# Turned samples of the deformable convolution: one two-bank PSUM tensor and one hand-over per tap in place of two groups

A Trainium2 kernel in raw Bass, reviewed for correctness before it was run.

## The reference

~~~python
import numpy as np
import jax
import jax.numpy as jnp
def _softmax(x, axis=-1):
    return jax.nn.softmax(x, axis=axis)
def _gelu(x):
    return jax.nn.gelu(x, approximate=True)
def _silu(x):
    return jax.nn.silu(x)
def _sigmoid(x):
    return jax.nn.sigmoid(x)
def _layernorm(x, axis=-1, eps=1e-5):
    m = jnp.mean(x, axis=axis, keepdims=True)
    v = jnp.var(x, axis=axis, keepdims=True)
    return (x - m) / jnp.sqrt(v + eps)
def _scatter_add(tgt, idx, src, axis=0):
    return tgt.at[idx].add(src)
def _segment_sum(src, seg, n):
    return jax.ops.segment_sum(src, seg, n)
kernel_name = 'mk_conv_seq_d1_conv_nchw128_33be1f'
def setup_inputs(seed: int = 0):
    np.random.seed(seed)
    _w = jnp.asarray
    def _rec_inputs():
        import jax
        import jax.numpy as jnp
        _gk = jax.random.key(seed)
        x = -0.0006128 + 1 * jax.random.normal(jax.random.fold_in(_gk, 1), (4, 128, 80, 80), jnp.float32)
        return x
    x = _rec_inputs()
    def _L0_conv_setup():
        import jax, jax.numpy as jnp
        import numpy as np
        EPS = 1e-05
        def _conv(x, w, pad=1):
            return jax.lax.conv_general_dilated(x, w, window_strides=(1, 1), padding=[(pad, pad), (pad, pad)], dimension_numbers=('NCHW', 'OIHW', 'NCHW'))
        def _bn(x, g, b, m, v):
            inv = g / jnp.sqrt(v + EPS)
            return x * inv[None, :, None, None] + (b - m * inv)[None, :, None, None]
        def _deform_conv(x, offset, w):
            B, C, H, W = x.shape
            K = 9
            off = offset.reshape(B, K, 2, H, W)
            dy, dx = (off[:, :, 0], off[:, :, 1])
            ky = (jnp.arange(K) // 3).astype(x.dtype)[:, None, None]
            kx = (jnp.arange(K) % 3).astype(x.dtype)[:, None, None]
            hh = jnp.arange(H, dtype=x.dtype)[:, None]
            ww = jnp.arange(W, dtype=x.dtype)[None, :]
            py = dy + (hh - 1.0 + ky)
            px = dx + (ww - 1.0 + kx)
            y0 = jnp.floor(py)
            x0 = jnp.floor(px)
            ty = py - y0
            tx = px - x0
            y0i = y0.astype(jnp.int32)
            x0i = x0.astype(jnp.int32)
            x_flat = x.reshape(B, C, H * W)
            def corner(yi, xi, wgt):
                valid = (yi >= 0) & (yi < H) & (xi >= 0) & (xi < W)
                idx = jnp.clip(yi, 0, H - 1) * W + jnp.clip(xi, 0, W - 1)
                g = jax.vmap(lambda xf, i: xf[:, i.reshape(-1)])(x_flat, idx)
                g = g.reshape(B, C, K, H, W)
                return g * (wgt * valid.astype(x.dtype))[:, None]
            s = corner(y0i, x0i, (1 - ty) * (1 - tx)) + corner(y0i, x0i + 1, (1 - ty) * tx) + corner(y0i + 1, x0i, ty * (1 - tx)) + corner(y0i + 1, x0i + 1, ty * tx)
            wr = w.reshape(w.shape[0], C, K)
            return jnp.einsum('bckhw,ock->bohw', s, wr)
        key = jax.random.key(seed)
        ks = jax.random.split(key, 16)
        B, C, H, W = (4, 128, 80, 80)
        Cp = 128
        sc = (2.0 / (C * 9)) ** 0.5
        inp = {'x': jax.random.normal(ks[0], (B, C, H, W), jnp.float32), 'w_normal': jax.random.normal(ks[1], (Cp, C, 3, 3), jnp.float32) * sc, 'w_offx': jax.random.normal(ks[2], (9, C, 3, 3), jnp.float32) * 0.01, 'w_offy': jax.random.normal(ks[3], (9, C, 3, 3), jnp.float32) * 0.01, 'w_dx': jax.random.normal(ks[4], (Cp, C, 3, 3), jnp.float32) * sc, 'w_dy': jax.random.normal(ks[5], (Cp, C, 3, 3), jnp.float32) * sc, 'w_fusion': jax.random.normal(ks[6], (Cp, 3 * Cp, 3, 3), jnp.float32) * (2.0 / (3 * Cp * 9)) ** 0.5, 'bn1_g': jnp.ones((Cp,), jnp.float32), 'bn1_b': jnp.zeros((Cp,), jnp.float32), 'bn1_m': jax.random.normal(ks[7], (Cp,), jnp.float32) * 0.1, 'bn1_v': jax.random.uniform(ks[8], (Cp,), jnp.float32) + 0.5, 'w_conv2': jax.random.normal(ks[9], (Cp, Cp, 3, 3), jnp.float32) * (2.0 / (Cp * 9)) ** 0.5, 'bn2_g': jnp.ones((Cp,), jnp.float32), 'bn2_b': jnp.zeros((Cp,), jnp.float32), 'bn2_m': jax.random.normal(ks[10], (Cp,), jnp.float32) * 0.1, 'bn2_v': jax.random.uniform(ks[11], (Cp,), jnp.float32) + 0.5}
        return inp
    _L0_conv_all = _L0_conv_setup()
    _L0_conv_in = {k: v for k, v in _L0_conv_all.items() if k in ('w_normal', 'w_offx', 'w_offy', 'w_dx', 'w_dy', 'w_fusion', 'bn1_g', 'bn1_b', 'bn1_m', 'bn1_v', 'w_conv2', 'bn2_g', 'bn2_b', 'bn2_m', 'bn2_v', )}
    del _L0_conv_all
    return {
        "x": x,
        "L0_conv_w_normal": _L0_conv_in["w_normal"],
        "L0_conv_w_offx": _L0_conv_in["w_offx"],
        "L0_conv_w_offy": _L0_conv_in["w_offy"],
        "L0_conv_w_dx": _L0_conv_in["w_dx"],
        "L0_conv_w_dy": _L0_conv_in["w_dy"],
        "L0_conv_w_fusion": _L0_conv_in["w_fusion"],
        "L0_conv_bn1_g": _L0_conv_in["bn1_g"],
        "L0_conv_bn1_b": _L0_conv_in["bn1_b"],
        "L0_conv_bn1_m": _L0_conv_in["bn1_m"],
        "L0_conv_bn1_v": _L0_conv_in["bn1_v"],
        "L0_conv_w_conv2": _L0_conv_in["w_conv2"],
        "L0_conv_bn2_g": _L0_conv_in["bn2_g"],
        "L0_conv_bn2_b": _L0_conv_in["bn2_b"],
        "L0_conv_bn2_m": _L0_conv_in["bn2_m"],
        "L0_conv_bn2_v": _L0_conv_in["bn2_v"],
    }
def reference(x, L0_conv_w_normal, L0_conv_w_offx, L0_conv_w_offy, L0_conv_w_dx, L0_conv_w_dy, L0_conv_w_fusion, L0_conv_bn1_g, L0_conv_bn1_b, L0_conv_bn1_m, L0_conv_bn1_v, L0_conv_w_conv2, L0_conv_bn2_g, L0_conv_bn2_b, L0_conv_bn2_m, L0_conv_bn2_v):
    import jax
    import jax.numpy as jnp
    def _L0_conv_ref(x, w_normal, w_offx, w_offy, w_dx, w_dy, w_fusion, bn1_g, bn1_b, bn1_m, bn1_v, w_conv2, bn2_g, bn2_b, bn2_m, bn2_v):
        import jax, jax.numpy as jnp
        import numpy as np
        EPS = 1e-05
        def _conv(x, w, pad=1):
            return jax.lax.conv_general_dilated(x, w, window_strides=(1, 1), padding=[(pad, pad), (pad, pad)], dimension_numbers=('NCHW', 'OIHW', 'NCHW'))
        def _bn(x, g, b, m, v):
            inv = g / jnp.sqrt(v + EPS)
            return x * inv[None, :, None, None] + (b - m * inv)[None, :, None, None]
        def _deform_conv(x, offset, w):
            B, C, H, W = x.shape
            K = 9
            off = offset.reshape(B, K, 2, H, W)
            dy, dx = (off[:, :, 0], off[:, :, 1])
            ky = (jnp.arange(K) // 3).astype(x.dtype)[:, None, None]
            kx = (jnp.arange(K) % 3).astype(x.dtype)[:, None, None]
            hh = jnp.arange(H, dtype=x.dtype)[:, None]
            ww = jnp.arange(W, dtype=x.dtype)[None, :]
            py = dy + (hh - 1.0 + ky)
            px = dx + (ww - 1.0 + kx)
            y0 = jnp.floor(py)
            x0 = jnp.floor(px)
            ty = py - y0
            tx = px - x0
            y0i = y0.astype(jnp.int32)
            x0i = x0.astype(jnp.int32)
            x_flat = x.reshape(B, C, H * W)
            def corner(yi, xi, wgt):
                valid = (yi >= 0) & (yi < H) & (xi >= 0) & (xi < W)
                idx = jnp.clip(yi, 0, H - 1) * W + jnp.clip(xi, 0, W - 1)
                g = jax.vmap(lambda xf, i: xf[:, i.reshape(-1)])(x_flat, idx)
                g = g.reshape(B, C, K, H, W)
                return g * (wgt * valid.astype(x.dtype))[:, None]
            s = corner(y0i, x0i, (1 - ty) * (1 - tx)) + corner(y0i, x0i + 1, (1 - ty) * tx) + corner(y0i + 1, x0i, ty * (1 - tx)) + corner(y0i + 1, x0i + 1, ty * tx)
            wr = w.reshape(w.shape[0], C, K)
            return jnp.einsum('bckhw,ock->bohw', s, wr)
        out_normal = _conv(x, w_normal)
        offset = jnp.concatenate([_conv(x, w_offx), _conv(x, w_offy)], axis=1)
        out_x = _deform_conv(x, offset, w_dx)
        out_y = _deform_conv(x, offset, w_dy)
        out = _conv(jnp.concatenate([out_normal, out_x, out_y], axis=1), w_fusion)
        out = jax.nn.relu(_bn(out, bn1_g, bn1_b, bn1_m, bn1_v))
        out = _bn(_conv(out, w_conv2), bn2_g, bn2_b, bn2_m, bn2_v)
        return jax.nn.relu(out + x)
    def _gn(v, G=32, eps=1e-5):
        B_, C_, H_, W_ = v.shape
        g = v.reshape(B_, G, C_ // G, H_, W_)
        m = jnp.mean(g, axis=(2, 3, 4), keepdims=True)
        s = jnp.var(g, axis=(2, 3, 4), keepdims=True)
        return ((g - m) / jnp.sqrt(s + eps)).reshape(v.shape)
    def _ln_c(v, eps=1e-6):
        m = jnp.mean(v, axis=1, keepdims=True)
        s = jnp.var(v, axis=1, keepdims=True)
        return (v - m) / jnp.sqrt(s + eps)
    def _ln_t(v, eps=1e-5):
        m = jnp.mean(v, axis=-1, keepdims=True)
        s = jnp.var(v, axis=-1, keepdims=True)
        return (v - m) / jnp.sqrt(s + eps)
    def _to_tokens(v):
        B_, C_, H_, W_ = v.shape
        return v.reshape(B_, C_, H_ * W_).transpose(0, 2, 1)
    def _from_tokens(t, like):
        B_, C_, H_, W_ = like.shape
        return t.transpose(0, 2, 1).reshape(B_, C_, H_, W_)
    x = _L0_conv_ref(x, L0_conv_w_normal, L0_conv_w_offx, L0_conv_w_offy, L0_conv_w_dx, L0_conv_w_dy, L0_conv_w_fusion, L0_conv_bn1_g, L0_conv_bn1_b, L0_conv_bn1_m, L0_conv_bn1_v, L0_conv_w_conv2, L0_conv_bn2_g, L0_conv_bn2_b, L0_conv_bn2_m, L0_conv_bn2_v)
    return x
_drawn_inputs = setup_inputs
def setup_inputs(seed=0):
    import zlib
    import numpy as np
    out = dict(_drawn_inputs(seed))
    spreads = {'L0_conv_bn1_g': (1.0, 0.2),
     'L0_conv_bn1_b': (0.0, 0.1),
     'L0_conv_bn2_g': (1.0, 0.2),
     'L0_conv_bn2_b': (0.0, 0.1)}
    factors = {}
    for name, (base, spread) in spreads.items():
        noise = np.random.default_rng([zlib.crc32(name.encode()), seed]).standard_normal(out[name].shape)
        drawn = base * np.exp(spread * noise) if base else spread * noise
        out[name] = jnp.asarray(drawn.astype(out[name].dtype))
    for name, factor in factors.items():
        out[name] = (out[name] * factor).astype(out[name].dtype)
    return out
~~~

## The kernel before

This version passed the check below.

~~~python
from contextlib import ExitStack
import numpy as np
import concourse.bass as bass
from concourse import mybir
F32 = mybir.dt.float32
F32R = mybir.dt.float32r
I32 = mybir.dt.int32
ALU = mybir.AluOpType
ACT = mybir.ActivationFunctionType
B, C, H, W = 4, 128, 80, 80
TAPS = 9
EPS = 1e-5
ROWS = 8
STRIPS = H // ROWS
NS = B * STRIPS
PIX = ROWS * W
TILES = PIX // 128
HALF = PIX // 2
HR = ROWS // 2
PITCH = W + 2
SLOT_ROWS = ROWS + 2
SLOT = SLOT_ROWS * PITCH
LEAD = 2
CELLS = 6912
PART = 768
PARTS = CELLS // PART
FLAT = B * CELLS + 2 * PART
CELL = 4 * C
assert (H + 2 * LEAD - 1) * PITCH + 1 <= CELLS and CELLS % PART == 0
NORMAL, DEFX, DEFY, FUSE, SECOND = 0, 9, 18, 27, 54
NW = 63
OFFC = 2 * TAPS
WCOLS = NW * C + TAPS * OFFC
CHUNKS = [(0, TAPS * OFFC + DEFX * C)] + [(TAPS * OFFC + g * C, TAPS * OFFC + (g + 18) * C) for g in (DEFX, FUSE, FUSE + 18)]
assert CHUNKS[-1][1] == WCOLS
GSLOTS = 15
PER = TILES * TAPS
STEPS = NS + 4
SLICES = [
    [("C", 0, 0, 9), ("C", 1, 0, 2)],
    [("C", 1, 2, 9), ("O", 0, 0, 3)],
    [("O", 1, 0, 3), ("F", 0, 0, 8)],
    [("F", 0, 8, 19)],
    [("F", 0, 19, 27), ("F", 1, 0, 3)],
    [("F", 1, 3, 14)],
    [("F", 1, 14, 25)],
    [("F", 1, 25, 27), ("N", 0, 0, 9)],
    [("N", 1, 0, 9)],
]
GROUPS = {"O": 3, "F": 27, "N": 9, "C": 9}
FIRST_SLICES = [
    [("O", 0, 0, 3), ("O", 1, 0, 3)],
    [("F", 0, 0, 7)],
    [("F", 0, 7, 16)],
    [("F", 0, 16, 25)],
    [("F", 0, 25, 27), ("F", 1, 0, 7)],
    [("F", 1, 7, 16)],
    [("F", 1, 16, 25)],
    [("F", 1, 25, 27), ("N", 0, 0, 7)],
    [("N", 0, 7, 9), ("N", 1, 0, 9)],
]
FIRST_STEPS = 4
WEIGHTS_AT = {1: {7: 2}, 2: {1: 3}}
def done(slices):
    return [[(j, h) for j, h, a, b in s if b == GROUPS[j]] for s in slices]
BN_STEPS = 9
NIDX = 10
NCONST = 128 + 2 * TILES * TAPS + 4 * (STEPS + 1)
class Flags:
    def __init__(self, i=None, table=True):
        mid = i is None
        self.strip = mid or i < NS
        self.nxt = mid or i + 1 < NS
        self.load = mid or i + 2 < NS
        self.top = mid or 1 <= i < NS
        self.bot = mid or 1 <= i <= NS
        self.fuse = mid or 2 <= i < NS + 2
        self.mtop = mid or 3 <= i < NS + 2
        self.mbot = mid or 3 <= i <= NS + 2
        self.resid = mid or 3 <= i < NS + 3
        self.second = mid or 4 <= i < NS + 4
        first = not mid and i < FIRST_STEPS
        self.slices = FIRST_SLICES if first else SLICES
        self.done = done(self.slices)
        self.turn = 2 if first else 3
        self.weights = {} if mid else WEIGHTS_AT.get(i, {})
        self.table = table if mid else i < (B - 1) * PARTS
    def has(self, job):
        return {"O": self.nxt, "F": self.fuse, "N": self.strip, "C": self.second}[job]
def run_steps(eng, step, table=None):
    def loop(first, last, with_table):
        with eng.Fori(first, last, 2) as i:
            for par in range(2):
                step(i + par, par, Flags(table=with_table))
    def straight(first, last):
        for i in range(first, last):
            step(i, i % 2, Flags(i))
    straight(0, 6)
    if table is None:
        loop(6, NS - 2, False)
    else:
        loop(6, table - 1, True)
        straight(table - 1, table + 1)
        loop(table + 1, NS - 2, False)
    straight(NS - 2, STEPS)
def at_least(eng, sem, value):
    if isinstance(value, int) and value <= 0:
        return
    eng.wait_ge(sem, value)
def deform_block(nc, x, xflat, xpix, weights, bn, const, out):
    ctx = ExitStack()
    with ctx:
        def sb(name, shape, dt=F32):
            return ctx.enter_context(nc.sbuf_tensor(name, shape, dt))
        def sem(name):
            return ctx.enter_context(nc.semaphore(name))
        table = nc.dram_tensor("cell_table", (B * CELLS, CELL), F32).ap()
        w_hi = sb("w_hi", [128, WCOLS], F32R)
        taps_hi = w_hi[:, TAPS * OFFC:WCOLS]
        w_lo = sb("w_lo", [128, NW * C], F32R)
        w_off = sb("w_off", [128, 3, 2, 4, 32], F32R)
        bnp = sb("bnp", [128, 8])
        scale1 = sb("scale1", [128, 4])
        var, root, rec = (sb(n, [128, 2]) for n in ("var", "root", "rec"))
        cst = sb("cst", [128, NCONST])
        ident = cst[:, 0:128]
        base_y = cst[:, 128:128 + PER].rearrange("p (j k) -> p j k", k=TAPS)
        base_x = cst[:, 128 + PER:128 + 2 * PER].rearrange("p (j k) -> p j k", k=TAPS)
        per_strip = 128 + 2 * PER
        x_raw = sb("x_raw", [128, SLOT])
        x_hi = sb("x_hi", [128, 2, SLOT_ROWS, PITCH], F32R)
        x_lo = sb("x_lo", [128, 2, SLOT_ROWS, PITCH], F32R)
        feat = sb("feat", [128, 2, 6, SLOT_ROWS, PITCH], F32R)
        mid = sb("mid", [128, 2, 2, SLOT_ROWS, PITCH], F32R)
        late = sb("late", [128, 18 * C])
        resid = late[:, 0:2 * PIX].rearrange("p (a n) -> p a n", n=PIX)
        mid_f = late[:, 2 * PIX:3 * PIX].rearrange("p (a n) -> p a n", n=HALF)
        off_c = sb("off_c", [96, PIX])
        off_s = sb("off_s", [128, TILES, 3, OFFC])
        off_f = sb("off_f", [128, TILES, OFFC])
        pos = sb("pos", [128, 2, TILES, TAPS])
        cell_i = sb("cell_i", [128, 2, TILES, TAPS], I32)
        cell_f = sb("cell_f", [128, 2, TILES, TAPS])
        above = sb("above", [128, 2, TILES, TAPS])
        wgt = sb("wgt", [128, 2, 2, 2, TILES, TAPS])
        index = sb("index", [128, 2, TILES, TAPS], I32)
        cells = sb("cells", [128, GSLOTS, CELL])
        mixed = sb("mixed", [128, 2, TILES, 2 * C])
        samp = sb("samp", [128, 2, TILES, C])
        samp_hi = sb("samp_hi", [128, 2, PIX], F32R)
        samp_lo = sb("samp_lo", [128, 2, PIX], F32R)
        def bank(name):
            return ctx.enter_context(nc.psum_tensor(name, [128, 512], F32))
        acc = [bank(f"acc{n}") for n in range(4)]
        turned = [bank(f"turned{n}") for n in range(2)]
        work = [bank(f"work{n}") for n in range(2)]
        TG = [(0, 3), (3, 5)]
        w_in = [sem(f"w_in{n}") for n in range(len(CHUNKS))]
        cst_in = sem("cst_in")
        bn_in = sem("bn_in")
        w_hi_done, w_lo_done = sem("w_hi_done"), sem("w_lo_done")
        zeroed = sem("zeroed")
        off_zero = sem("off_zero")
        bn_step, root_done = sem("bn_step"), sem("root_done")
        x_in, x_hi_done, x_lo_done = sem("x_in"), sem("x_hi_done"), sem("x_lo_done")
        first_table, table_part = sem("first_table"), sem("table_part")
        o_done, o_out = sem("o_done"), sem("o_out")
        p_done, p_out = sem("p_done"), sem("p_out")
        idx_step, idx_ready = sem("idx_step"), sem("idx_ready")
        cells_in = [sem(f"cells_in{n}") for n in range(GSLOTS)]
        slot_taken = sem("slot_taken")
        upper_done, mixed_done = sem("upper_done"), sem("mixed_done")
        left_done, samp_done = sem("left_done"), sem("samp_done")
        samp_turned = sem("samp_turned")
        samp_hi_done, samp_lo_done = sem("samp_hi_done"), sem("samp_lo_done")
        tap_done = sem("tap_done")
        acc_hi_done, acc_lo_done = sem("acc_hi_done"), sem("acc_lo_done")
        n_done, n_hi_done, n_lo_done = sem("n_done"), sem("n_hi_done"), sem("n_lo_done")
        top_done, bot_done = sem("top_done"), sem("bot_done")
        f_done, f_out, mid_hi_done, mid_lo_done = sem("f_done"), sem("f_out"), sem("mid_hi_done"), sem("mid_lo_done")
        mtop_done, mbot_done = sem("mtop_done"), sem("mbot_done")
        c_done, c_out = sem("c_done"), sem("c_out")
        resid_in = [sem("resid_in0"), sem("resid_in1")]
        out_ready = sem("out_ready")
        out_stored = [sem("out_stored0"), sem("out_stored1")]
        def strip_const(c, n):
            return cst[:, bass.ds(per_strip + n + 4 * c, 1)] if not isinstance(c, int) else \
                cst[:, per_strip + 4 * c + n:per_strip + 4 * c + n + 1]
        def stage(n):
            a, b = CHUNKS[n]
            if n == 0:
                return cells[:, :, :].rearrange("p a b -> p (a b)")[:, a:b]
            return late[:]
        block = ctx.enter_context(nc.Block())
        @block.sync
        def _(eng):
            def load_x(c):
                start = c * (ROWS * PITCH) + c // STRIPS * (CELLS - H * PITCH) + (1 + PITCH * (LEAD - 1))
                at_least(eng, x_lo_done, c)
                eng.dma_start(x_raw[:], xflat[:, bass.ds(start, SLOT)]).then_inc(x_in, 16)
            def fill(first, n, sem_):
                for row in range(2):
                    src = xpix[bass.ds(first + row * PITCH, n), :]
                    pairs = bass.AP(tensor=src.tensor, offset=src.offset, ap=[[C, n], [1, 2 * C]])
                    eng.dma_start(table[bass.ds(first, n), row * 2 * C:(row + 1) * 2 * C], pairs).then_inc(sem_, 16)
            def load_weights(n):
                a, b = CHUNKS[n]
                eng.dma_start(stage(n), weights[:, a:b]).then_inc(w_in[n], 16)
            load_weights(0)
            load_x(0)
            eng.dma_start(cst[:], const).then_inc(cst_in, 16)
            eng.dma_start(bnp[:], bn).then_inc(bn_in, 16)
            fill(0, CELLS, first_table)
            load_weights(1)
            load_x(1)
            def step(i, par, fl):
                if isinstance(i, int) and i == 0:
                    eng.wait_ge(samp_done, PER // 3)
                if fl.load:
                    load_x(i + 2)
                if isinstance(i, int) and i == 1:
                    eng.wait_ge(w_lo_done, 2)
                    load_weights(2)
                    eng.wait_ge(w_lo_done, 3)
                    load_weights(3)
                if fl.resid:
                    s = i - 3
                    slot = 1 - par
                    if isinstance(i, int) and s == 0:
                        eng.wait_ge(w_lo_done, 4)
                    at_least(eng, out_stored[slot], 16 * (s // 2) if isinstance(s, int) else 8 * (s - slot))
                    eng.dma_start(resid[:, slot], x[:, bass.ds(s * PIX, PIX)]).then_inc(resid_in[slot], 16)
                if fl.table:
                    at_least(eng, table_part, 32 * i)
                    fill(CELLS + i * PART, PART, table_part)
                if fl.second:
                    s = i - 4
                    at_least(eng, out_ready, 2 * s + 2)
                    eng.dma_start(out[:, bass.ds(s * PIX, PIX)], resid[:, par]).then_inc(out_stored[par], 16)
            run_steps(eng, step, table=(B - 1) * PARTS)
            for par in range(2):
                eng.wait_ge(out_stored[par], 16 * (NS // 2))
            eng.wait_ge(table_part, 32 * (B - 1) * PARTS)
        @block.gpsimd
        def _(eng):
            eng.memset(feat[:].bitcast(F32), 0.0).then_inc(zeroed, 1)
            eng.memset(mid[:].bitcast(F32), 0.0).then_inc(zeroed, 1)
            def gather(c, par, b):
                at_least(eng, idx_ready, c + 1)
                for q in range(PER):
                    k, j, g = q // TILES, q % TILES, q % GSLOTS
                    at_least(eng, mixed_done, PER * c + q - GSLOTS + 1)
                    if not isinstance(c, int):
                        eng.sem_inc(slot_taken, 1)
                    eng.indirect_dma_start(
                        out=cells[:, g, :], out_offset=None, in_=table[0:(b + 1) * CELLS, :],
                        in_offset=bass.IndirectOffsetOnAxis(ap=index[:, par, j, k:k + 1], axis=0),
                    ).then_inc(cells_in[g], 16)
            eng.wait_ge(w_hi_done, 1)
            eng.wait_ge(w_lo_done, 1)
            for b in range(B):
                if b == 0:
                    eng.wait_ge(first_table, 32)
                else:
                    eng.wait_ge(table_part, 32 * PARTS * b)
                first = b * STRIPS
                if b == 0:
                    for c in range(2):
                        gather(c, c, b)
                    first = 2
                with eng.Fori(first, (b + 1) * STRIPS, 2) as c:
                    for par in range(2):
                        gather(c + par, par, b)
        @block.tensor
        def _(eng):
            def wcol(base, n):
                return slice((base + n) * C, (base + n + 1) * C)
            def offsets(par, half):
                for n in range(9):
                    ky, (w, part) = n // 3, ((0, x_hi), (1, x_hi), (0, x_lo))[n % 3]
                    rows = slice(half * HR + ky, half * HR + ky + HR)
                    ins = eng.matmul(work[half][:, 0:HR * PITCH], w_off[:, ky, w].rearrange("p g n -> p (g n)"),
                                     part[:, par, rows, :], start=(n == 0), stop=(n == 8), skip_group_check=True)
                ins.then_inc(o_done, 1)
            def turn_offsets():
                for j in range(TILES):
                    ins = eng.transpose(work[1][:, j * 96:(j + 1) * 96], off_c[:, j * 128:(j + 1) * 128],
                                        ident[0:96, 0:96])
                ins.then_inc(p_done, 1)
            def three(dst, w, hi, lo, start, stop):
                eng.matmul(dst, taps_hi[:, w], hi, start=start, stop=False, skip_group_check=True)
                eng.matmul(dst, taps_hi[:, w], lo, start=False, stop=False, skip_group_check=True)
                return eng.matmul(dst, w_lo[:, w], hi, start=False, stop=stop, skip_group_check=True)
            def conv(job, half, a, b, par):
                for n in range(a, b):
                    g, k = n // TAPS, n % TAPS
                    rows = slice(half * HR + k // 3, half * HR + k // 3 + HR)
                    cols = slice(k % 3, k % 3 + W)
                    if job == "F":
                        hi, lo, base = feat[:, par, 2 * g, rows, cols], feat[:, par, 2 * g + 1, rows, cols], FUSE
                    elif job == "N":
                        hi, lo, base = x_hi[:, par, rows, cols], x_lo[:, par, rows, cols], NORMAL
                    else:
                        hi, lo, base = mid[:, par, 0, rows, cols], mid[:, par, 1, rows, cols], SECOND
                    ins = three(work[half][:, 0:HALF], wcol(base, n), hi, lo, n == 0, n == GROUPS[job] - 1)
                if b == GROUPS[job]:
                    ins.then_inc({"F": f_done, "N": n_done, "C": c_done}[job], 1)
            def turn_samples(T, tp):
                for g, (a, b) in enumerate(TG):
                    at_least(eng, samp_done, TILES * T + b)
                    at_least(eng, samp_lo_done, 2 * T - 1 + g)
                    for j in range(a, b):
                        ins = eng.transpose(turned[g][:, (j - a) * 128:(j - a + 1) * 128], samp[:, tp, j, :], ident)
                    ins.then_inc(samp_turned, 1)
            def deform_tap(T, tp, k):
                at_least(eng, samp_lo_done, 2 * T + 2)
                for d, base in enumerate((DEFX, DEFY)):
                    for half in range(2):
                        px = slice(half * HALF, (half + 1) * HALF)
                        ins = three(acc[2 * d + half][:, 0:HALF], wcol(base, k), samp_hi[:, tp, px],
                                    samp_lo[:, tp, px], k == 0, k == TAPS - 1)
                ins.then_inc(tap_done, 1)
            eng.wait_ge(cst_in, 16)
            eng.wait_ge(w_lo_done, 1)
            eng.wait_ge(x_lo_done, 1)
            offsets(0, 0)
            offsets(0, 1)
            eng.wait_ge(o_out, 2)
            turn_offsets()
            eng.wait_ge(w_lo_done, 2)
            turn_samples(0, 0)
            def step(i, par, fl):
                early = isinstance(i, int) and i < 4
                for k in range(TAPS):
                    T = i * TAPS + k
                    tp = (par + k) % 2
                    if k == fl.turn and fl.nxt:
                        at_least(eng, o_out, 2 * (i + 1) + 2)
                    if fl.strip and (k < TAPS - 1 or fl.nxt):
                        turn_samples(T + 1, 1 - tp)
                    if k == fl.turn and fl.nxt:
                        turn_offsets()
                    for job, half, a, b in fl.slices[k]:
                        if not fl.has(job):
                            continue
                        if a == 0 and job == "C":
                            if half == 0:
                                at_least(eng, mtop_done, i - 4)
                                at_least(eng, mbot_done, i - 3)
                            if not isinstance(i, int) or i - 1 < NS:
                                at_least(eng, n_lo_done, 2 * (i - 1) + half + 1)
                            elif i - 3 < NS:
                                at_least(eng, f_out, 2 * (i - 3) + half + 1)
                            else:
                                at_least(eng, c_out, 2 * (i - 5) + half + 1)
                        if a == 0 and job == "O":
                            if half == 0:
                                at_least(eng, x_lo_done, i + 2)
                            if not early:
                                at_least(eng, c_out, 2 * (i - 4) + half + 1)
                            elif i:
                                at_least(eng, n_lo_done, 2 * (i - 1) + half + 1)
                            else:
                                at_least(eng, p_out, 1)
                        if a == 0 and job == "F":
                            if isinstance(i, int) and i == 2 and half == 0:
                                eng.wait_ge(w_lo_done, 3)
                            if half == 0:
                                at_least(eng, top_done, i - 2)
                                at_least(eng, bot_done, i - 1)
                            if not fl.nxt:
                                at_least(eng, c_out, 2 * (i - 4) + half + 1)
                            elif half == 0:
                                at_least(eng, o_out, 2 * (i + 1) + 1)
                            else:
                                at_least(eng, p_out, i + 2)
                        if isinstance(i, int) and i == 2 and job == "F" and half == 0 and b > 18 >= a:
                            eng.wait_ge(w_lo_done, 4)
                        if a == 0 and job == "N":
                            if not early or i >= 2:
                                at_least(eng, f_out, 2 * (i - 2) + half + 1)
                            elif half == 0:
                                at_least(eng, o_out, 2 * (i + 1) + 1)
                            else:
                                at_least(eng, p_out, i + 2)
                        if job == "O":
                            offsets(1 - par, half)
                        else:
                            conv(job, half, a, b, par)
                    if fl.strip:
                        if k == 0:
                            at_least(eng, acc_lo_done, 4 * i)
                        deform_tap(T, tp, k)
            run_steps(eng, step)
        @block.scalar
        def _(eng):
            def copy(dst, src, scale=None):
                if scale is None:
                    return eng.activation(dst, src, ACT.Copy)
                return eng.activation(dst, src, ACT.Copy, scale=scale)
            def x_high(c, par):
                at_least(eng, x_in, 16 * c + 16)
                at_least(eng, n_done, 2 * (c - 2) + 2)
                copy(x_hi[:, par].rearrange("p r w -> p (r w)"), x_raw[:]).then_inc(x_hi_done, 1)
            def off_evac(s, half):
                at_least(eng, o_done, 2 * s + half + 1)
                if half == 0:
                    at_least(eng, p_done, s)
                for kx in range(3):
                    g = slice(32 * kx, 32 * kx + 32)
                    ins = copy(off_c[g, half * HALF:(half + 1) * HALF].rearrange("p (r w) -> p r w", w=W),
                               work[half][g, 0:HR * PITCH].rearrange("p (r w) -> p r w", w=PITCH)[:, :, kx:kx + W])
                ins.then_inc(o_out, 1)
            def turned_evac(s):
                at_least(eng, p_done, s + 1)
                at_least(eng, idx_step, NIDX * (s - 1) + 2)
                copy(off_s[:], work[1][:, 0:TILES * 96].rearrange("p (j g n) -> p j g n", g=3, n=32)[:, :, :, 0:OFFC])\
                    .then_inc(p_out, 1)
            def upper(T, c, k, par, tp):
                at_least(eng, samp_done, TILES * (T - 1))
                for j in range(TILES):
                    g, n = (k * TILES + j) % GSLOTS, (k * TILES + j) // GSLOTS + 1
                    at_least(eng, cells_in[g], (PER // GSLOTS * 16) * c + 16 * n)
                    copy(mixed[:, tp, j], cells[:, g, 0:2 * C], scale=wgt[:, par, 0, 0, j, k:k + 1])\
                        .then_inc(upper_done, 1)
            def left(T, k, par, tp):
                at_least(eng, samp_turned, 2 * T - 2)
                for j in range(TILES):
                    at_least(eng, mixed_done, TILES * T + j + 1)
                    copy(samp[:, tp, j], mixed[:, tp, j, 0:C], scale=wgt[:, par, 0, 1, j, k:k + 1]).then_inc(left_done, 1)
            def samples_high(T, tp):
                for g, (a, b) in enumerate(TG):
                    at_least(eng, samp_turned, 2 * T + g + 1)
                    if g == 0:
                        at_least(eng, tap_done, T - 1)
                    n = (b - a) * 128
                    copy(samp_hi[:, tp, a * 128:b * 128], turned[g][:, 0:n]).then_inc(samp_hi_done, 1)
            def weights_high(n):
                a, b = CHUNKS[n]
                eng.wait_ge(w_in[n], 16)
                copy(w_hi[:, a:b], stage(n)).then_inc(w_hi_done, 1)
            weights_high(0)
            x_high(0, 0)
            off_evac(0, 0)
            off_evac(0, 1)
            turned_evac(0)
            eng.wait_ge(bn_step, 1)
            eng.activation(root[:], var[:], ACT.Sqrt).then_inc(root_done, 1)
            weights_high(1)
            upper(0, 0, 0, 0, 0)
            left(0, 0, 0, 0)
            x_high(1, 1)
            upper(1, 0, 1, 0, 1)
            samples_high(0, 0)
            left(1, 1, 0, 1)
            upper(2, 0, 2, 0, 0)
            eng.wait_ge(bn_step, BN_STEPS)
            eng.wait_ge(zeroed, 2)
            def step(i, par, fl):
                for k in range(TAPS):
                    T = i * TAPS + k
                    tp = (par + k) % 2
                    if fl.strip and k < TAPS - 2:
                        left(T + 2, k + 2, par, tp)
                    elif fl.strip and fl.nxt:
                        left(T + 2, k + 2 - TAPS, 1 - par, tp)
                    if fl.strip and (k < TAPS - 1 or fl.nxt):
                        samples_high(T + 1, 1 - tp)
                    if k in fl.weights:
                        weights_high(fl.weights[k])
                    if fl.strip and k < TAPS - 3:
                        upper(T + 3, i, k + 3, par, 1 - tp)
                    elif fl.strip and fl.nxt:
                        upper(T + 3, i + 1, k + 3 - TAPS, 1 - par, 1 - tp)
                    if k == fl.turn and fl.nxt:
                        turned_evac(i + 1)
                    for job, half in fl.done[k]:
                        if job == "O" and fl.nxt:
                            off_evac(i + 1, half)
                        if job == "F" and (fl.fuse or fl.mbot):
                            s = i - 2
                            rows = slice(1 + half * HR, 1 + half * HR + HR)
                            if half == 0 and fl.mtop:
                                at_least(eng, mid_lo_done, 2 * s)
                                at_least(eng, c_done, 2 * (s - 2) + 2)
                                copy(mid[:, par, :, 0, 1:1 + W], mid[:, 1 - par, :, ROWS, 1:1 + W].bitcast(F32),
                                     scale=strip_const(s, 2)).then_inc(mtop_done, 1)
                            if fl.fuse:
                                if isinstance(i, int) and s == 0 and half == 0:
                                    eng.wait_ge(w_lo_done, 4)
                                at_least(eng, f_done, 2 * s + half + 1)
                                at_least(eng, mid_lo_done, 2 * (s - 1) + half + 1)
                                eng.activation(mid_f[:, half], work[half][:, 0:HALF], ACT.Relu, bias=scale1[:, 1:2],
                                               scale=scale1[:, 0:1]).then_inc(f_out, 1)
                                at_least(eng, f_out, 2 * s + half + 1)
                                at_least(eng, c_done, 2 * (s - 2) + 2)
                                copy(mid[:, par, 0, rows, 1:1 + W],
                                     mid_f[:, half].rearrange("p (r w) -> p r w", w=W)).then_inc(mid_hi_done, 1)
                            if half == 0 and fl.mbot:
                                if fl.fuse:
                                    at_least(eng, mid_lo_done, 2 * s + 1)
                                else:
                                    at_least(eng, mid_lo_done, 2 * s)
                                at_least(eng, c_done, 2 * (s - 3) + 2)
                                copy(mid[:, 1 - par, :, SLOT_ROWS - 1, 1:1 + W], mid[:, par, :, 1, 1:1 + W].bitcast(F32),
                                     scale=strip_const(s - 1, 3)).then_inc(mbot_done, 1)
                        if job == "N" and fl.strip:
                            rows = slice(1 + half * HR, 1 + half * HR + HR)
                            at_least(eng, f_done, 2 * (i - 2) + 2)
                            if half == 0 and fl.top:
                                at_least(eng, acc_lo_done, 4 * i)
                                at_least(eng, n_lo_done, 2 * i)
                                copy(feat[:, par, :, 0, 1:1 + W], feat[:, 1 - par, :, ROWS, 1:1 + W].bitcast(F32),
                                     scale=strip_const(i, 2)).then_inc(top_done, 1)
                            at_least(eng, n_done, 2 * i + half + 1)
                            copy(feat[:, par, 0, rows, 1:1 + W],
                                 work[half][:, 0:HALF].rearrange("p (r w) -> p r w", w=W)).then_inc(n_hi_done, 1)
                            if half == 1 and fl.load:
                                x_high(i + 2, par)
                        if job == "C" and fl.second:
                            s = i - 4
                            at_least(eng, c_out, 2 * s + half + 1)
                            part = resid[:, par, half * HALF:(half + 1) * HALF]
                            eng.activation(part, part, ACT.Relu, bias=scale1[:, 3:4]).then_inc(out_ready, 1)
                if fl.strip:
                    at_least(eng, tap_done, TAPS * i + TAPS)
                    for d in range(2):
                        for half in range(2):
                            rows = slice(1 + half * HR, 1 + half * HR + HR)
                            copy(feat[:, par, 2 + 2 * d, rows, 1:1 + W],
                                 acc[2 * d + half][:, 0:HALF].rearrange("p (r w) -> p r w", w=W)).then_inc(acc_hi_done, 1)
                if fl.bot:
                    if fl.strip:
                        at_least(eng, acc_lo_done, 4 * i + 3)
                        at_least(eng, n_lo_done, 2 * i + 1)
                    else:
                        at_least(eng, acc_lo_done, 4 * i)
                        at_least(eng, n_lo_done, 2 * i)
                    copy(feat[:, 1 - par, :, SLOT_ROWS - 1, 1:1 + W], feat[:, par, :, 1, 1:1 + W].bitcast(F32),
                         scale=strip_const(i - 1, 3)).then_inc(bot_done, 1)
            run_steps(eng, step)
        @block.vector
        def _(eng):
            def low(dst, src, hi):
                return eng.tensor_tensor(dst, src, hi.bitcast(F32), ALU.subtract)
            def x_low(c, par):
                at_least(eng, x_hi_done, c + 1)
                low(x_lo[:, par].rearrange("p r w -> p (r w)"), x_raw[:],
                    x_hi[:, par].rearrange("p r w -> p (r w)")).then_inc(x_lo_done, 1)
            def indices(s, par):
                at_least(eng, p_out, s + 1)
                n = [0]
                def link(ins):
                    n[0] += 1
                    ins.then_inc(idx_step, 1)
                    eng.wait_ge(idx_step, NIDX * s + n[0])
                link(eng.tensor_tensor(off_f[:], off_s[:, :, 0], off_s[:, :, 1], ALU.add))
                link(eng.tensor_tensor(off_f[:], off_f[:], off_s[:, :, 2], ALU.add))
                eng.scalar_tensor_tensor(out=pos[:, 0], in0=off_f[:, :, 0:TAPS], scalar=strip_const(s, 0), in1=base_y,
                                         op0=ALU.add, op1=ALU.add)
                link(eng.tensor_tensor(pos[:, 1], off_f[:, :, TAPS:OFFC], base_x, ALU.add))
                link(eng.tensor_scalar(pos[:], pos[:], float(-LEAD), float(H), ALU.max, ALU.min))
                link(eng.tensor_copy(cell_i[:], pos[:]))
                link(eng.tensor_copy(cell_f[:], cell_i[:]))
                link(eng.tensor_tensor(above[:], cell_f[:], pos[:], ALU.is_gt))
                link(eng.tensor_tensor(cell_f[:], cell_f[:], above[:], ALU.subtract))
                link(eng.tensor_tensor(wgt[:, par, 1], pos[:], cell_f[:], ALU.subtract))
                eng.tensor_scalar(wgt[:, par, 0], wgt[:, par, 1], -1.0, 1.0, ALU.mult, ALU.add)
                link(eng.scalar_tensor_tensor(out=above[:, 0], in0=cell_f[:, 0], scalar=float(PITCH), in1=cell_f[:, 1],
                                              op0=ALU.mult, op1=ALU.add))
                assert n[0] == NIDX
                eng.tensor_scalar(index[:, par], above[:, 0], strip_const(s, 1), None, ALU.add).then_inc(idx_ready, 1)
                eng.wait_ge(idx_ready, s + 1)
            def sample(T, k, par, tp):
                for j in range(TILES):
                    at_least(eng, upper_done, TILES * T + j + 1)
                    eng.scalar_tensor_tensor(
                        out=mixed[:, tp, j], in0=cells[:, (k * TILES + j) % GSLOTS, 2 * C:4 * C],
                        scalar=wgt[:, par, 1, 0, j, k:k + 1], in1=mixed[:, tp, j], op0=ALU.mult, op1=ALU.add,
                    ).then_inc(mixed_done, 1)
                for j in range(TILES):
                    at_least(eng, left_done, TILES * T + j + 1)
                    eng.scalar_tensor_tensor(
                        out=samp[:, tp, j], in0=mixed[:, tp, j, C:2 * C],
                        scalar=wgt[:, par, 1, 1, j, k:k + 1], in1=samp[:, tp, j], op0=ALU.mult, op1=ALU.add,
                    ).then_inc(samp_done, 1)
            def samples_low(T, tp):
                for g, (a, b) in enumerate(TG):
                    at_least(eng, samp_hi_done, 2 * T + g + 1)
                    n = (b - a) * 128
                    low(samp_lo[:, tp, a * 128:b * 128], turned[g][:, 0:n], samp_hi[:, tp, a * 128:b * 128])\
                        .then_inc(samp_lo_done, 1)
            def weights_low(n):
                a, b = CHUNKS[n]
                eng.wait_ge(w_hi_done, n + 1)
                skip = TAPS * OFFC if n == 0 else 0
                low(w_lo[:, a + skip - TAPS * OFFC:b - TAPS * OFFC], stage(n)[:, skip:], w_hi[:, a + skip:b])\
                    .then_inc(w_lo_done, 1)
            offw = stage(0)[:, 0:TAPS * OFFC].rearrange("p (y x n) -> p y x n", x=3, n=OFFC)
            offh = w_hi[:, 0:TAPS * OFFC].rearrange("p (y x n) -> p y x n", x=3, n=OFFC)
            eng.memset(w_off[:, :, :, :, :].bitcast(F32), 0.0).then_inc(off_zero, 1)
            eng.wait_ge(off_zero, 1)
            eng.wait_ge(w_hi_done, 1)
            for ky in range(3):
                low(w_off[:, ky, 1, 0:3, 0:OFFC], offw[:, ky], offh[:, ky])
                eng.tensor_copy(w_off[:, ky, 0, 0:3, 0:OFFC], offh[:, ky].bitcast(F32))
            weights_low(0)
            x_low(0, 0)
            eng.wait_ge(bn_in, 16)
            g, bb, m, v = (bnp[:, :].rearrange("p (n q) -> p q n", q=4)[:, q, :] for q in range(4))
            sc, bi = (scale1[:, :].rearrange("p (n q) -> p q n", q=2)[:, q, :] for q in range(2))
            steps = [0]
            def bn_link(ins):
                steps[0] += 1
                ins.then_inc(bn_step, 1)
                eng.wait_ge(bn_step, steps[0])
            bn_link(eng.tensor_scalar(var[:], v, EPS, None, ALU.add))
            eng.wait_ge(root_done, 1)
            bn_link(eng.reciprocal(rec[:], root[:]))
            bn_link(eng.tensor_tensor(rec[:], rec[:], var[:], ALU.mult))
            bn_link(eng.tensor_tensor(rec[:], rec[:], root[:], ALU.add))
            bn_link(eng.tensor_scalar(rec[:], rec[:], 0.5, None, ALU.mult))
            bn_link(eng.reciprocal(rec[:], rec[:]))
            bn_link(eng.tensor_tensor(sc, rec[:], g, ALU.mult))
            bn_link(eng.tensor_tensor(bi, m, sc, ALU.mult))
            bn_link(eng.tensor_tensor(bi, bb, bi, ALU.subtract))
            assert steps[0] == BN_STEPS
            eng.wait_ge(cst_in, 16)
            indices(0, 0)
            weights_low(1)
            sample(0, 0, 0, 0)
            x_low(1, 1)
            sample(1, 1, 0, 1)
            samples_low(0, 0)
            def step(i, par, fl):
                for k in range(TAPS):
                    T = i * TAPS + k
                    tp = (par + k) % 2
                    if fl.strip and k < TAPS - 2:
                        sample(T + 2, k + 2, par, tp)
                    elif fl.strip and fl.nxt:
                        sample(T + 2, k + 2 - TAPS, 1 - par, tp)
                    if fl.strip and (k < TAPS - 1 or fl.nxt):
                        samples_low(T + 1, 1 - tp)
                    if k in fl.weights:
                        weights_low(fl.weights[k])
                    if k == fl.turn and fl.nxt:
                        indices(i + 1, 1 - par)
                    for job, half in fl.done[k]:
                        rows = slice(1 + half * HR, 1 + half * HR + HR)
                        if job == "F" and fl.fuse:
                            s = i - 2
                            at_least(eng, mid_hi_done, 2 * s + half + 1)
                            low(mid[:, par, 1, rows, 1:1 + W], mid_f[:, half].rearrange("p (r w) -> p r w", w=W),
                                mid[:, par, 0, rows, 1:1 + W]).then_inc(mid_lo_done, 1)
                        if job == "N" and fl.strip:
                            at_least(eng, n_hi_done, 2 * i + half + 1)
                            low(feat[:, par, 1, rows, 1:1 + W],
                                work[half][:, 0:HALF].rearrange("p (r w) -> p r w", w=W),
                                feat[:, par, 0, rows, 1:1 + W]).then_inc(n_lo_done, 1)
                            if half == 1 and fl.load:
                                x_low(i + 2, par)
                        if job == "C" and fl.second:
                            s = i - 4
                            at_least(eng, c_done, 2 * s + half + 1)
                            if half == 0:
                                at_least(eng, resid_in[par],
                                         16 * (s // 2) + 16 if isinstance(s, int) else 8 * (s - par) + 16)
                            part = resid[:, par, half * HALF:(half + 1) * HALF]
                            eng.scalar_tensor_tensor(out=part, in0=work[half][:, 0:HALF], scalar=scale1[:, 2:3],
                                                     in1=part, op0=ALU.mult, op1=ALU.add).then_inc(c_out, 1)
                if fl.strip:
                    for d in range(2):
                        for half in range(2):
                            rows = slice(1 + half * HR, 1 + half * HR + HR)
                            at_least(eng, acc_hi_done, 4 * i + 2 * d + half + 1)
                            low(feat[:, par, 3 + 2 * d, rows, 1:1 + W],
                                acc[2 * d + half][:, 0:HALF].rearrange("p (r w) -> p r w", w=W),
                                feat[:, par, 2 + 2 * d, rows, 1:1 + W]).then_inc(acc_lo_done, 1)
            run_steps(eng, step)
def shape_constants():
    c = np.zeros((128, NCONST), np.float32)
    c[:, 0:128] = np.eye(128)
    p = np.arange(128)[:, None, None]
    j = np.arange(TILES)[None, :, None]
    k = np.arange(TAPS)[None, None, :]
    c[:, 128:128 + PER] = ((128 * j + p) // W + k // 3 - 1).reshape(128, PER)
    c[:, 128 + PER:128 + 2 * PER] = ((128 * j + p) % W + k % 3 - 1).reshape(128, PER)
    for s in range(STEPS + 1):
        b, r = s // STRIPS, s % STRIPS
        c[:, 128 + 2 * PER + 4 * s:128 + 2 * PER + 4 * s + 4] = (
            ROWS * r, b * CELLS + LEAD * PITCH + 2, float(r != 0), float(r != STRIPS - 1))
    return c
def kernel(x, L0_conv_w_normal, L0_conv_w_offx, L0_conv_w_offy, L0_conv_w_dx, L0_conv_w_dy, L0_conv_w_fusion,
           L0_conv_bn1_g, L0_conv_bn1_b, L0_conv_bn1_m, L0_conv_bn1_v, L0_conv_w_conv2,
           L0_conv_bn2_g, L0_conv_bn2_b, L0_conv_bn2_m, L0_conv_bn2_v):
    import concourse.bacc as bacc
    from concourse.bass_utils import run_bass_kernel_spmd
    x = np.asarray(x)
    def columns(w):
        w = np.asarray(w)
        return w.transpose(1, 2, 3, 0).reshape(w.shape[1], -1)
    woff = np.concatenate([np.asarray(L0_conv_w_offx), np.asarray(L0_conv_w_offy)])
    woff = np.concatenate([woff[0::2], woff[1::2]])
    fuse = np.asarray(L0_conv_w_fusion)
    weights = np.concatenate(
        [columns(woff), columns(L0_conv_w_normal), columns(L0_conv_w_dx), columns(L0_conv_w_dy)]
        + [columns(fuse[:, g * C:(g + 1) * C]) for g in range(3)] + [columns(L0_conv_w_conv2)], axis=1)
    xflat = np.zeros((C, FLAT), x.dtype)
    for b in range(B):
        img = xflat[:, b * CELLS + 1:b * CELLS + 1 + (H + 2 * LEAD) * PITCH].reshape(C, H + 2 * LEAD, PITCH)
        img[:, LEAD:LEAD + H, 1:1 + W] = x[b]
    xpix = np.ascontiguousarray(xflat.T)
    bn = np.stack([np.asarray(v) for v in (L0_conv_bn1_g, L0_conv_bn1_b, L0_conv_bn1_m, L0_conv_bn1_v,
                                           L0_conv_bn2_g, L0_conv_bn2_b, L0_conv_bn2_m, L0_conv_bn2_v)], axis=1)
    arrays = {"x": np.ascontiguousarray(x.transpose(1, 0, 2, 3).reshape(C, B * H * W)), "xflat": xflat, "xpix": xpix,
              "weights": np.ascontiguousarray(weights), "bn": np.ascontiguousarray(bn), "const": shape_constants()}
    nc = bacc.Bacc("TRN2", target_bir_lowering=False, num_devices=1)
    args = [nc.dram_tensor(f"in_{n}", a.shape, mybir.dt.from_np(a.dtype), kind="ExternalInput").ap()
            for n, a in arrays.items()]
    out = nc.dram_tensor("out", (C, B * H * W), F32, kind="ExternalOutput").ap()
    deform_block(nc, *args, out)
    r = run_bass_kernel_spmd(nc, [{f"in_{n}": a for n, a in arrays.items()}], core_ids=[0])
    return np.ascontiguousarray(r.results[0]["out"].reshape(C, B, H, W).transpose(1, 0, 2, 3))
~~~

## The change

The five transposes of a tap's samples used to go to two separate PSUM banks in groups of three and two, each group with its own semaphore step, ScalarE copy and VectorE subtract. This version puts all five into one two-bank tensor, `turned` of `[128, 1024]`, and hands over a whole tap at a time. ScalarE then makes `samp_hi` with one 640-column copy and VectorE makes `samp_lo` with one 640-column subtract. That saves two instructions and their fixed cost, and several semaphore operations, on every tap.

~~~diff
--- before.py
+++ after.py
@@ -151,11 +151,10 @@
         samp_lo = sb("samp_lo", [128, 2, PIX], F32R)
         def bank(name):
             return ctx.enter_context(nc.psum_tensor(name, [128, 512], F32))
         acc = [bank(f"acc{n}") for n in range(4)]
-        turned = [bank(f"turned{n}") for n in range(2)]
+        turned = ctx.enter_context(nc.psum_tensor("turned", [128, 1024], F32))
         work = [bank(f"work{n}") for n in range(2)]
-        TG = [(0, 3), (3, 5)]
         w_in = [sem(f"w_in{n}") for n in range(len(CHUNKS))]
         cst_in = sem("cst_in")
         bn_in = sem("bn_in")
         w_hi_done, w_lo_done = sem("w_hi_done"), sem("w_lo_done")
@@ -305,16 +304,15 @@
                     ins = three(work[half][:, 0:HALF], wcol(base, n), hi, lo, n == 0, n == GROUPS[job] - 1)
                 if b == GROUPS[job]:
                     ins.then_inc({"F": f_done, "N": n_done, "C": c_done}[job], 1)
             def turn_samples(T, tp):
-                for g, (a, b) in enumerate(TG):
-                    at_least(eng, samp_done, TILES * T + b)
-                    at_least(eng, samp_lo_done, 2 * T - 1 + g)
-                    for j in range(a, b):
-                        ins = eng.transpose(turned[g][:, (j - a) * 128:(j - a + 1) * 128], samp[:, tp, j, :], ident)
-                    ins.then_inc(samp_turned, 1)
+                at_least(eng, samp_done, TILES * T + TILES)
+                at_least(eng, samp_lo_done, T)
+                for j in range(TILES):
+                    ins = eng.transpose(turned[:, j * 128:(j + 1) * 128], samp[:, tp, j, :], ident)
+                ins.then_inc(samp_turned, 1)
             def deform_tap(T, tp, k):
-                at_least(eng, samp_lo_done, 2 * T + 2)
+                at_least(eng, samp_lo_done, T + 1)
                 for d, base in enumerate((DEFX, DEFY)):
                     for half in range(2):
                         px = slice(half * HALF, (half + 1) * HALF)
                         ins = three(acc[2 * d + half][:, 0:HALF], wcol(base, k), samp_hi[:, tp, px],
@@ -423,19 +421,16 @@
                     at_least(eng, cells_in[g], (PER // GSLOTS * 16) * c + 16 * n)
                     copy(mixed[:, tp, j], cells[:, g, 0:2 * C], scale=wgt[:, par, 0, 0, j, k:k + 1])\
                         .then_inc(upper_done, 1)
             def left(T, k, par, tp):
-                at_least(eng, samp_turned, 2 * T - 2)
+                at_least(eng, samp_turned, T - 1)
                 for j in range(TILES):
                     at_least(eng, mixed_done, TILES * T + j + 1)
                     copy(samp[:, tp, j], mixed[:, tp, j, 0:C], scale=wgt[:, par, 0, 1, j, k:k + 1]).then_inc(left_done, 1)
             def samples_high(T, tp):
-                for g, (a, b) in enumerate(TG):
-                    at_least(eng, samp_turned, 2 * T + g + 1)
-                    if g == 0:
-                        at_least(eng, tap_done, T - 1)
-                    n = (b - a) * 128
-                    copy(samp_hi[:, tp, a * 128:b * 128], turned[g][:, 0:n]).then_inc(samp_hi_done, 1)
+                at_least(eng, samp_turned, T + 1)
+                at_least(eng, tap_done, T - 1)
+                copy(samp_hi[:, tp], turned[:, 0:PIX]).then_inc(samp_hi_done, 1)
             def weights_high(n):
                 a, b = CHUNKS[n]
                 eng.wait_ge(w_in[n], 16)
                 copy(w_hi[:, a:b], stage(n)).then_inc(w_hi_done, 1)
@@ -584,13 +579,10 @@
                         out=samp[:, tp, j], in0=mixed[:, tp, j, C:2 * C],
                         scalar=wgt[:, par, 1, 1, j, k:k + 1], in1=samp[:, tp, j], op0=ALU.mult, op1=ALU.add,
                     ).then_inc(samp_done, 1)
             def samples_low(T, tp):
-                for g, (a, b) in enumerate(TG):
-                    at_least(eng, samp_hi_done, 2 * T + g + 1)
-                    n = (b - a) * 128
-                    low(samp_lo[:, tp, a * 128:b * 128], turned[g][:, 0:n], samp_hi[:, tp, a * 128:b * 128])\
-                        .then_inc(samp_lo_done, 1)
+                at_least(eng, samp_hi_done, T + 1)
+                low(samp_lo[:, tp], turned[:, 0:PIX], samp_hi[:, tp]).then_inc(samp_lo_done, 1)
             def weights_low(n):
                 a, b = CHUNKS[n]
                 eng.wait_ge(w_hi_done, n + 1)
                 skip = TAPS * OFFC if n == 0 else 0
~~~

## The check

The check is the build for the chip, then a run in the instruction-level simulator with its race detector on. The run must end, and the outputs must be finite and agree with the reference within bounds. The ways it can end:

A. it passes
B. a data race: two accesses to the same memory (SBUF, PSUM or DRAM) that nothing orders, a PSUM bank conflict among them
C. a semaphore race: a wait that different increments can meet, or an increment or clear that is not ordered with a wait and can change what the wait sees
D. deadlock or hang: instructions wait on each other for ever, whether the build finds the cycle, the simulator stops, or the run times out
E. NaN or inf turns up in an output or on the way
F. wrong values: finite, but they differ from the reference by more than the check allows
G. a read of memory that was never written or still holds another tile's data, or an access out of bounds
H. the build refuses the kernel: no space, an operand or instruction that the hardware rules do not allow, or a check of the builder such as low-precision accumulation
I. the chip stops the program with an error

## The review, before the run

**PSUM space and banks.** `acc` takes four banks, `turned` 1024 × 4 B = 4 KiB (two banks) and `work` two. The total is 16 KiB per partition, the same as before. `turned` follows four whole banks, so it starts on a bank edge. The transposes write `turned[:, j * 128:(j + 1) * 128]`: j = 0..3 cover columns 0–511, the first bank, and j = 4 covers 512–639, the second. No TensorE output crosses a bank. Columns 640–1023 are never read.

**Reads across banks.** `copy(samp_hi[:, tp], turned[:, 0:PIX])` and the matching `low` read 640 columns over two banks. The Trainium skill, "Advanced Engine Details and Errata", says that trn2 may read several PSUM banks in one instruction; the one-bank limit is on a matmul output. `low` still has one PSUM input and one SBUF input. This is the least familiar place, and the only one that a builder rule might touch.

**Written bits.** Four fp32 transposes share a bank where three did. Nothing accumulates there, and `turn_offsets` already packs five into `work[1]`.

**Semaphore counts.** `samp_turned`, `samp_hi_done` and `samp_lo_done` now rise once per tap, and every wait on them was rescaled.
- `turn_samples(T)` waits for `samp_lo_done` ≥ T, so the subtract of T−1 is finished. The old second group waited for 2T, which is the same event.
- `samples_high(T)` waits for `samp_turned` ≥ T+1, raised by the fifth transpose. TensorE finishes in program order, so this covers all five.
- `samples_low(T)` waits for `samp_hi_done` ≥ T+1, and `deform_tap(T)` for `samp_lo_done` ≥ T+1 (was 2T+2).
- `left(T)` waits for `samp_turned` ≥ T−1, so tap T−2 has left `samp[:, tp]` (was 2T−2).

No use of `TG`, `turned[g]` or a doubled count remains. Each of these semaphores has one incrementing engine. At T = 0 the values 0 and −1 are dropped by `at_least`.

**Bank sharing.** For each tap TensorE writes, ScalarE reads, VectorE reads, then TensorE writes the next tap, each step behind a semaphore of the one before. No two engines can be in either bank together.

**Double buffers.** `samp_hi[:, tp]` is written after `at_least(eng, tap_done, T - 1)`, so `deform_tap(T-2)` has read it. `samp_lo[:, tp]` inherits that order through `samp_hi_done`. TensorE reads `samp` only after `samp_done` ≥ 5T+5. `mixed` and `cells` keep their waits.

**Deadlock.** The first three transposes now also wait for samples 3 and 4 and for the previous tap's whole subtract.
- At trip T, TensorE's `turn_samples(T+1)` needs `sample(T+1)` and `samples_low(T)`, both of VectorE's trip T−1.
- `samples_low(T)` needs `samples_high(T)`, of ScalarE's trip T−1, which needs `turn_samples(T)`, of TensorE's trip T−1.
- `left(T+1)` in ScalarE's trip T−1 needs only the turn of T−1.

Every edge points to an earlier trip or an earlier place in the same trip. The two old groups ran back to back on every engine, and by this walk merging them closes no cycle.

**Start.** `turn_samples(0, 0)` needs `samp_done` 5. ScalarE then runs `samples_high(0, 0)` at `samp_turned` 1 and `left(1, ...)`, which lets `sample(1, ...)` and `samples_low(0, 0)` finish. TensorE's step 0 then has `samp_done` 10 and `samp_lo_done` 1 for tap 1.

**End.** In strip 39 with k = 8, `fl.nxt` is false and all three engines skip the next tap, so the counts end at 360.

**Shapes and numerics.** Source and destination are both `[128, 640]`, and pixel order stays 128·j + p as in `samp_hi[:, tp, px]`. The high and low split is the same arithmetic on the same elements.

Chances: A 93%, B 2%, C 0.5%, D 1%, E 0.3%, F 0.7%, G 0.5%, H 1.5%, I 0.5%.
Forecast: A.

## The result

The version passed the check. It also gave the right result on a Trainium2 chip.

## Why

The hand-over is a closed chain per tap, and each link was rescaled together with its increments. The version passed the check, and the result on a Trainium2 chip was right.

**Reuse of `turned`.** TensorE waits with `at_least(eng, samp_lo_done, T)` before it writes tap T. VectorE raises that count once per tap, after its subtract, so value T means taps 0 to T−1 have been subtracted. ScalarE's read of the same tap lies before VectorE's, because `samples_low` waits for `samp_hi_done` ≥ T+1. One wait therefore covers both readers of both banks. Had it asked for T−1, TensorE could have overwritten the previous tap while ScalarE or VectorE still read it: a race and a possible bank conflict (not run).

**All five transposes before the copy.** `ins.then_inc(samp_turned, 1)` sits after the loop, so it hangs on the transpose for j = 4. The Trainium skill, "TensorE: Matmul & The Clock Gate", has matmuls start and end in program order, so the last one's increment stands for all five. TensorE also waits for `samp_done` ≥ 5T+5 first, so no column of `samp` is read early.

**Double buffers.** `samples_high(T)` keeps `at_least(eng, tap_done, T - 1)`, so `deform_tap(T-2)` has finished with `samp_hi[:, tp]` and `samp_lo[:, tp]`. The write of `samp_lo` follows through `samp_hi_done`. In the old code only the first group carried this wait; the merged copy still has it. `left(T)` waits for `samp_turned` ≥ T−1, so tap T−2 has been transposed out of `samp[:, tp]`.

**The scale of the counts.** A forgotten factor of two would have been fatal. Suppose `left` had kept `2 * T - 2`.
- `left(3)` would ask for 4, which means tap 3 already transposed.
- On ScalarE it stands in strip 0 at k = 1. On TensorE, `turn_samples(3)` stands in strip 0 at k = 2 and waits for `samp_done` 20.
- That count needs VectorE's `sample(3)`, whose second loop waits for `left_done` 16, which `left(3)` itself starts to give.
- ScalarE would wait for TensorE, TensorE for VectorE, and VectorE for ScalarE (not run).

All waits on the three rescaled semaphores were changed, and no use of `TG` is left. There are 40 strips of 9 taps. The last tap is T = 359, `deform_tap` asks for 360, and the counts end at 360.

**Deadlock by coarser steps.** The first three transposes now wait for later events than before. `turn_samples(T+1)` in TensorE's trip T needs `sample(T+1)` and `samples_low(T)`, which VectorE issues one trip earlier. Those need `samples_high(T)` and `left(T+1)` of ScalarE's same earlier trip, and TensorE's turn of T in that trip. Nothing points forward.

**Banks and operands.** Columns 0–511 and 512–639 fall either side of the bank edge, and 128 divides 512, so no transpose crosses it. Only the ScalarE and VectorE reads do, and the skill page "Advanced Engine Details and Errata" lets one trn2 instruction read several PSUM banks. VectorE still has one PSUM input; the other is `samp_hi` in SBUF.

**Not settled.** No timing is shown. The old groups let one bank be filled while the other was still being read, and this version gives that overlap up, so whether it is faster is open. No run with a single wait loosened is shown, so the need for each wait rests on reading the code.

## On a chip

A simulator pass leaves open whether the silicon reads 640 columns over two PSUM banks in one ScalarE copy and one VectorE subtract. The skill page "Advanced Engine Details and Errata" allows such reads on trn2, and the right result on the chip agrees with it. That result does not show the speed or every possible timing.

## The review in hindsight

The forecast was right. The deciding step was to go through every wait on the three semaphores and match old and new values, closing with "No use of `TG`, `turned[g]` or a doubled count remains." The walk over trips then showed that merging the groups closes no cycle, and the end count of 360 was worked out from the strips.

The read across two banks was named as the least familiar place and closed with the skill's statement on multi-bank reads, with a small chance left for a builder rule. The build accepted it.

One sentence is looser than the code: "`left(T+1)` in ScalarE's trip T−1 needs only the turn of T−1." It also waits for `mixed_done`, which the first loop of VectorE's `sample(T+1)` raises. That wait was not changed, and VectorE issues that loop at the start of the same trip, ahead of its own wait for `left_done`, so the conclusion stands.

## What to carry to other kernels

When several hand-overs are merged into one, list every wait on each semaphore whose rate changes and rewrite each as "which tap must be finished"; one left at the old scale can hang the kernel. Check that the merged part keeps, for each semaphore, the strictest wait of the old parts, that the increment sits on the last instruction of the group, and that the engine finishes these instructions in order. When tiles are packed into a PSUM tensor of several banks, check that no TensorE output crosses a bank edge. On trn2 a read by ScalarE or VectorE may cross one; check then that no other engine is at work in any bank the read spans.
